# A change to a kernel

A Trainium2 kernel in raw Bass. Each change is traced through the code before it is run; then its result is given, and at the end why.

## The inputs

From the reference program:

~~~python
kernel_name = 'mk_seq_preln_d2_jaxref_r8_88e21c'
~~~

The reference program's inputs, by name, type and shape:

~~~text
L0_attn_x: float32 [16, 256, 128]
L0_attn_W1: float32 [128, 128]
L0_attn_b1: float32 [128]
L0_attn_W2: float32 [128, 16]
L0_attn_b2: float32 [16]
L0_attn_W3: float32 [128, 16]
L0_attn_b3: float32 [16]
L0_attn_A: float32 [128, 16]
L0_ffn_Wr: float32 [128, 9]
L0_ffn_Wg: float32 [9, 128, 352]
L0_ffn_Wu: float32 [9, 128, 352]
L0_ffn_Wd: float32 [9, 352, 128]
L1_attn_Wk: float32 [128, 128]
L1_attn_Wq: float32 [128, 128]
L1_attn_Wv: float32 [128, 128]
L1_attn_Wu: float32 [128, 128]
L1_attn_kln_w: float32 [8]
L1_attn_kln_b: float32 [8]
L1_attn_qln_w: float32 [8]
L1_attn_qln_b: float32 [8]
L1_ffn_centroids: float32 [64, 128]
L1_ffn_expert_biases: float32 [64]
L1_ffn_Ws_up: float32 [128, 64]
L1_ffn_Ws_down: float32 [64, 128]
L1_ffn_W_up: float32 [64, 128, 64]
L1_ffn_W_down: float32 [64, 64, 128]
~~~

## The kernel

This version passes the check below. Parts that the changes do not touch are left out, as marked.

~~~python
from contextlib import ExitStack
import concourse.bass as bass
from concourse import mybir
F32 = mybir.dt.float32
F32R = mybir.dt.float32r
BF16 = mybir.dt.bfloat16
I32 = mybir.dt.int32
ALU = mybir.AluOpType
ACT = mybir.ActivationFunctionType
AX = mybir.AxisListType
ds = bass.ds
P = 128
LN_EPS = 1e-5
BIG = 1.0e30
def apart(eng, passed):
    eng.sem_inc(passed, 1)
class Tickets:
    def __init__(self, eng, sem, base=0):
        self.eng, self.sem, self.base, self.n = eng, sem, base, 0
    def done(self, ins):
        ins.then_inc(self.sem, 1)
        self.n += 1
        return self.n
    def need(self, ticket):
        self.eng.wait_ge(self.sem, self.base + ticket)
    def link(self, ins):
        self.need(self.done(ins))
def bass_two_layers(nc, x, W1, b1, W2, b2, W3, b3, Wr, Wg, Wu, Wd, WkT, WqT, WvT, WuT, kln_w, kln_b, qln_w, qln_b,
                    cent, ebias, Ws_up, Ws_down, W_up, W_down, out):
    B, L, D = x.shape
    T = B * L
    NT = T // P
    N = W2.shape[1]
    M1 = D + 2 * N
    E1, _, I1 = Wg.shape
    JC = -(-I1 // P)
    IP = JC * P
    K1 = 2
    SUB = 4
# ... lines 40 to 48 left out
    with ExitStack() as ctx:
        def sb(name, shape, dt):
            return ctx.enter_context(nc.sbuf_tensor(name, shape, dt))
        def sem(name):
            return ctx.enter_context(nc.semaphore(name))
        ps = ctx.enter_context(nc.psum_tensor("ps", [P, 8, 512], F32))
        bank = [ps[:, i, :] for i in range(8)]
        x_res = sb("x_res", [P, NT, D], F32)
        ident = sb("ident", [P, P], F32)
        eps_c = sb("eps_c", [P, 1], F32)
        RT = 2 * SUB
        NR = NT // RT
# ... lines 61 to 65 left out
        gpi = sb("gpi", [P, NT * K1], I32)
        gps = sb("gps", [P, 2, 2 * K1], I32)
        yg = sb("yg", [P, 4, K1, D], F32)
        first = ExitStack()
        def sb1(name, shape, dt):
            return first.enter_context(nc.sbuf_tensor(name, shape, dt))
# ... lines 72 to 87 left out
        zrow = sb1("zrow", [P, P], F32)
# ... lines 89 to 106 left out
        base = sb1("base", [P, E1], F32)
# ... lines 108 to 139 left out
        E2, F2 = cent.shape[1], W_up.shape[2]
        K2 = 8
        NP2 = E2 * F2 // P
        WC = 512
# ... lines 144 to 157 stand in the diff
        H = 16
        S = D // H
# ... lines 160 to 196 stand in the diff
        nmh = sb2("nmh", [P, 2, H], F32R)
        pt = sb2("pt", [P, 2, 3, 4, P], F32)
        ot = sb2("ot", [P, 2, 4, 2 * P], F32)
        rc = sb2("rc", [P, 2, H], F32)
# ... lines 201 to 211 stand in the diff
        mr = sb("mr", [P, SUB, E2], F32)
        g4 = sb("g4", [P, 6, SUB, E2], F32)
# ... lines 214 to 219 stand in the diff
        hh4 = sb("hh4", [P, 3, TT], F32R)
        hl4 = sb("hl4", [P, 3, TT], F32R)
        oT4 = sb("oT4", [P, TT], F32)
        y4 = sb("y4", [P, 2, SUB, D], F32)
        NU = NP2 + 1
# ... lines 225 to 229 left out
        pool_own, dve_own, act_own = sem("pool_own"), sem("dve_own"), sem("act_own")
        dve_passed, pool_passed = sem("dve_passed"), sem("pool_passed")
# ... lines 232 to 236 left out
        scat = [sem("scat0"), sem("scat1")]
        tails = sem("tails")
        tails_in = sem("tails_in")
# ... lines 240 to 246 left out
        gps_r = sem("batch_rows")
# ... lines 248 to 259 left out
        c_in, c_const, c_w = sem("c_in"), sem("c_const"), sem("c_w")
        act_c, dve_c1, dve_cf = sem("act_c"), sem("dve_c1"), sem("dve_cf")
        xo_r = sem("rows_copied")
        c_mv, c_rs, c_xn, c_xT, c_xh, c_xl, c_z, c_zs, c_cen, c_sq, c_vs, c_rq, c_n, c_wb, c_nh, c_lo, c_dup, c_vp = (
# ... lines 264 to 266 left out
        c_T, c_qT, c_kT, c_S1, c_mx, c_nm, c_T2, c_q2, c_S2, c_P, c_PV, c_OT, c_F1, c_F2, c_F3, c_F4, c_F5, c_F6 = (
# ... lines 268 to 271 left out
        QU = E1 * I1 // (NPIECE // 2 - 1)
        QC = E1 * JC // (NPIECE // 2 - 1)
        stv = std[:, :].rearrange("p (e j d) -> p e j d", e=E1, j=JC)
        stc = std[:, :].rearrange("p (c d) -> p c d", d=D)
        wdf = wd2[:, :, :, :].rearrange("p c h d -> p (c h d)")
        ACT_1, ACT_2, DVE_1, DVE_2 = 5, 1, 22, 28
        SCATTERED = 16 * RT * K1
# ... lines 279 to 284 stand in the diff
        pool_h, u_sg0 = sem("pool_h"), sem("e_silu_shared")
        def rounds(turn):
            for k in range(NR + 1):
                turn(k, k < NR, k > 0)
        def z_of(s):
            return ps[:, 2 + 2 * s:4 + 2 * s, 0:2 * M1].rearrange("p b (a m) -> p b a m", a=2)
# ... lines 291 to 307 left out
                eng.wait_ge(u_hl, t * (NU - NU // 2) + u // 2 + 1)
        def rows(h, n):
            return slice((h % 4) * HW, (h % 4) * HW + n)
        def wait_q2(eng, b, c):
# ... lines 312 to 317 stand in the diff
            return w[:, c, :, :].rearrange("p h s -> p (h s)").unsqueeze(1).broadcast_to([P, 2, D])
        def turns(turn, eng):
            for i in range(-3, B):
                turn(i, i // 2, i % 2, 0 <= i < B, 1 <= i <= B, -1 <= i < B - 1, -2 <= i < B - 2, -3 <= i < B - 3, i < B - 4)
        block = ctx.enter_context(nc.Block())
        @block.sync
        def _(sp_):
            for i in range(4):
                n = NT // 4
                sp_.dma_start(x_res[:, i * n:(i + 1) * n, :], x_tok[:, i * n:(i + 1) * n, :]).then_inc(x_in[i], 16)
            for o, src in ((0, W1), (D, W2), (D + N, W3)):
                sp_.dma_start(w123[:, o:o + src.shape[1]], src).then_inc(small_in, 16)
            for r in range(2):
                for o, src in ((0, b1), (D, b2), (D + N, b3)):
                    n = src.shape[0]
                    sp_.dma_start(bias[:, r, o:o + n],
                                  src.rearrange("(a n) -> a n", a=1).broadcast_to([P, n])).then_inc(small_in, 16)
            sp_.dma_start(wr_s[:, :], Wr).then_inc(small_in, 16)
            for dst, src, arrived in ((stg, Wg, wg_in), (stu, Wu, wu_in)):
                sp_.dma_start(dst[:, :].rearrange("p (e i) -> p e i", e=E1), src.rearrange("e d i -> d e i")).then_inc(arrived, 16)
            for j in range(JC - 1):
                sp_.dma_start(stv[:, :, j, :], Wd[:, j * P:(j + 1) * P, :].rearrange("e p d -> p e d")).then_inc(wd_in, 16)
            sp_.dma_start(stv[0:R1, :, JC - 1, :],
                          Wd[:, (JC - 1) * P:I1, :].rearrange("e p d -> p e d")).then_inc(wd_in, 16)
            def load_block(b, u):
                src = sp_.value_load(blk_src[0:1, ds(b, 1)], min_val=0, max_val=(E1 - 1) * REG + T)
                sp_.dma_start(xb[:, u, :], xs[ds(src, P), :]).then_inc(xb_in[u], 16)
            for u in range(4):
                sp_.sem_inc(ys_out[u], 16)
            def store_block(b, u):
                sp_.wait_ge(yb_r, b + 1)
                sp_.dma_start(ys[ds(b * P, P), :], yb[:, u, :]).then_inc(ys_out[u], 16)
            sp_.wait_ge(tails, 1)
            for e in range(E1):
                first_row = sp_.value_load(tail[0:1, e:e + 1], min_val=0, max_val=(E1 - 1) * REG + T)
                sp_.dma_start(xs[ds(first_row, P), :], zrow[:, :]).then_inc(tails_in, 16)
            sp_.wait_ge(list_ready, 1)
            for s in range(2):
                sp_.wait_ge(scat[s], SCATTERED * (NR // 2))
# ... lines 357 to 362 stand in the diff
                if b >= 2:
                    store_block(b - 2, b - 2)
            with sp_.Fori(1, NBLK // 4 - 1) as it:
                for u in range(4):
                    b = it * 4 + u
                    sp_.wait_ge(xT_r, b + 1)
                    load_block(b + 4, u)
                    store_block(b - 2, (u - 2) % 4)
            for b in range(NBLK - 6, NBLK):
# ... lines 372 to 382 stand in the diff
            sp_.dma_start(ebi[:, :], ebias.rearrange("(a n) -> a n", a=1).broadcast_to([P, E2])).then_inc(sh_in, 16)
            PC = WC // D
            for c in range(NC):
                if c >= 2:
                    sp_.wait_ge(wd_done, c - 1)
                for q in range(PC):
                    pair = (c % (NC // 2)) * PC + q
                    dst = wst[:, c % 2, q * D:(q + 1) * D]
# ... lines 391 to 393 left out
                    else:
                        sp_.dma_start(dst, W_down[2 * pair:2 * pair + 2].rearrange("two f d -> (two f) d")).then_inc(w_in[c % 2], 16)
            for p in range(2):
                sp_.sem_inc(o_out[p], 16)
            for t in range(T // TT):
                sp_.wait_ge(u_y, t + 1)
                sp_.dma_start(out_tok[:, t * SUB:(t + 1) * SUB, :], y4[:, t % 2, :, :]).then_inc(o_out[t % 2], 16)
            for p in range(2):
                sp_.wait_ge(o_out[p], 16 * ((T // TT) // 2 + 1))
        @block.gpsimd
        def _(pool):
# ... lines 405 to 417 left out
            own.done(pool.affine_select(out=ident[:, :], in_=ident[:, :], compare_op=ALU.not_equal, fill=1.0,
                                        base=0, pattern=[[-1, P]], channel_multiplier=1))
            own.done(pool.affine_select(out=trif[:, :], in_=trif[:, :], compare_op=ALU.is_gt, fill=0.0,
                                        base=0, pattern=[[1, P]], channel_multiplier=-1))
# ... lines 422 to 425 left out
            def scatter_round(r):
# ... lines 427 to 429 left out
                for j in range(RT):
                    for c in range(K1):
                        pool.indirect_dma_start(
                            out=xs, out_offset=bass.IndirectOffsetOnAxis(ap=posi[:, r % 2, j, c:c + 1], axis=0),
                            in_=xo[:, r % 2, j, :], in_offset=None).then_inc(scat[r % 2], 16)
            for r in range(NR):
                scatter_round(r)
# ... lines 437 to 449 stand in the diff
                    for c in range(K1):
                        pool.indirect_dma_start(
                            out=yg[:, 2 * p + u, c, :], out_offset=None, in_=ys,
                            in_offset=bass.IndirectOffsetOnAxis(ap=gps[:, p, u * K1 + c:u * K1 + c + 1], axis=0),
# ... lines 454 to 477 stand in the diff
                                       op=ALU.mult).then_inc(c_n, 1)
                    pool.wait_ge(c_n, b * 2 + n)
                    pool.tensor_tensor(nq[:, 1, :, cols], nq[:, 0, :, cols], over_both(lnw, c), op=ALU.mult).then_inc(pool_w, 1)
                    pool.wait_ge(pool_w, b * 2 + n)
                    pool.tensor_tensor(nq[:, 0, :, cols], nq[:, 1, :, cols], over_both(lnb, c), op=ALU.add).then_inc(c_wb, 1)
            def p1_low(b, p):
                if not isinstance(b, int) or b >= 2:
# ... lines 485 to 491 stand in the diff
                                       dst[:, p, :, :, 0:S].bitcast(F32), op=ALU.subtract).then_inc(c_lo, 1)
            def p2_pool(b, p):
                if not isinstance(b, int) or b >= 2:
                    pool.wait_ge(c_PV, (b - 1) * 4)
                    apart(pool, pool_passed)
                pool.tensor_copy(vp[:, p, :, :, 0:S],
                                 zs[:, p, :, 2 * D:3 * D].rearrange("p u (h s) -> p u h s", h=H)).then_inc(c_vp, 1)
            def parts(c, p, loads):
                pool.wait_ge(w_in[p], loads)
                apart(pool, pool_passed)
                pool.tensor_copy(wh[:, ds(c * WC, WC)], wst[:, p, :]).then_inc(pool_h, 1)
                pool.wait_ge(pool_h, c + 1)
                apart(pool, pool_passed)
                pool.tensor_tensor(wl[:, ds(c * WC, WC)], wst[:, p, :], wh[:, ds(c * WC, WC)].bitcast(F32),
                                   op=ALU.subtract).then_inc(wd_done, 1)
            def shared_parts():
                pool.wait_ge(sh_in, 16 * 4)
                for rows_, cols in ((slice(0, P), slice(0, F2)), (slice(0, F2), slice(F2, F2 + D))):
                    pool.tensor_copy(shh[rows_, cols], shf[rows_, cols]).then_inc(sh_done, 1)
                pool.wait_ge(sh_done, 2)
                for rows_, cols in ((slice(0, P), slice(0, F2)), (slice(0, F2), slice(F2, F2 + D))):
                    pool.tensor_tensor(shl[rows_, cols], shf[rows_, cols], shh[rows_, cols].bitcast(F32),
                                       op=ALU.subtract).then_inc(sh_done, 1)
            def expert_rows():
                pool.tensor_tensor(id64[:, :], ident[:, 0:E2], ident[:, E2:2 * E2], op=ALU.add).then_inc(d_const, 1)
# ... lines 517 to 519 left out
                apart(pool, pool_passed)
                pool.tensor_copy(selr[:, :, :], id64[:, :].unsqueeze(2).broadcast_to([P, E2, F2])).then_inc(d_const, 1)
            def pool_turn(i, half, p, E, F, M, P1, G, A):
                if isinstance(i, int) and i == -3:
# ... lines 524 to 532 stand in the diff
                    parts(i, p, (half + 1) * (16 * WC // D))
                if P1:
                    p1_pool(i + 2, p)
                    p1_low(i + 2, p)
# ... lines 537 to 541 left out
            def pool_tile(t, p, before, N, S):
                for u in range(1, NU, 2):
                    pool.wait_ge(u_hh, t * NU + u + 1)
                    apart(pool, pool_passed)
                    pool.tensor_tensor(hl4[:, u % 3, :], h4[:, u % 3, :], hh4[:, u % 3, :].bitcast(F32),
                                       op=ALU.subtract).then_inc(u_hlp, 1)
            tiles_of(pool, pool_tile)
        @block.scalar
        def _(act):
# ... lines 551 to 558 left out
            def copy_T(dst, first_bank, ready, made, n, s):
                act.wait_ge(made, 2 * n + s + 1)
                act.activation(dst[:, s, :, :].rearrange("p k d -> p (k d)"), bank[first_bank + s][:, :],
                               ACT.Copy).then_inc(ready, 1)
            def w_high(k, arrived, n, src, hi):
                act.wait_ge(arrived, 16 * n)
                act.activation(hi, src, ACT.Copy).then_inc(w_hi, 1)
            def act_round(k, one, two):
                own1, own2 = Tickets(act, act_own, k * ACT_1), Tickets(act, act_own2, (k - 1) * ACT_2)
                r = k - 1
                cols, chunks = slice(r * QU, r * QU + QU), slice(r * QC, r * QC + QC)
# ... lines 570 to 589 left out
                if two:
# ... lines 591 to 594 left out
                    for s in range(2):
                        act.activation(xo[:, r % 2, s * SUB:(s + 1) * SUB, :], xm[:, s, :, :], ACT.Copy).then_inc(xo_r, 1)
# ... lines 597 to 602 left out
            def x_hi(b, v):
                act.wait_ge(xT_r, b + 1)
                act.activation(xbh[:, v, :], bank[0][:, 0:D], ACT.Copy).then_inc(xh_r, 1)
# ... lines 606 to 608 left out
            def h_hi(b, v):
                act.wait_ge(hT_r, b + 1)
                act.activation(hh[:, v, :], bank[2 + v][:, 0:IP], ACT.Copy).then_inc(hh_r, 1)
# ... lines 612 to 625 left out
                    x_hi(b + 1, (b + 1) % 2)
                if b < NBLK:
                    silu(b, b % 2)
                h_hi(b - 1, (b - 1) % 2)
# ... lines 630 to 637 stand in the diff
                act.wait_ge(act_d, n + 1)
                act.activation(rstd[:, p, :], lnv[:, p, :], ACT.Exp, scale=-0.5).then_inc(d_rs, 1)
            def x4_T(n, p):
                act.wait_ge(d_T, n + 1)
                act.activation(xnT4[:, :, :].rearrange("p k t -> p (k t)"), x4_bank(n)[:, :], ACT.Copy).then_inc(d_Tc, 1)
# ... lines 643 to 645 left out
            def x4_weights(n, p):
                act.wait_ge(d_cT, n + 1)
                act.activation(cwT[:, p, :], x4_bank(n)[:, :], ACT.Copy).then_inc(d_cw, 1)
            def act_turn(i, half, p, E, F, M, P1, G, A):
                if i == -3:
                    act.preload_act_table_set(TABLE)
                b1, b2 = i + 1, i + 2
                def exp(g):
                    if E:
# ... lines 655 to 657 left out
                        act.activation(pt[:, g % 2, 0:2, :, :].rearrange("p b j k -> p (b j k)"),
                                       ps[:, 0:2, :].rearrange("p b k -> p (b k)"), ACT.Exp).then_inc(c_P, 1)
                        act.activation(pt[:, g % 2, 2, :, :].rearrange("p j k -> p (j k)"), bank[2], ACT.Exp).then_inc(c_P, 1)
                def out_copy(g):
                    if E:
                        act.wait_ge(c_PV, i * 4 + g + 1)
                        act.activation(ot[:, p, g, :], bank[6][:, 0:2 * P], ACT.Copy).then_inc(c_OT, 1)
                def q2_copy(b, c):
                    act.wait_ge(c_T2, 2 * b + c + 1)
                    act.activation(q2T[:, 2 * c:2 * c + 2, :].rearrange("p g t -> p (g t)"), bank[7], ACT.Copy).then_inc(
                        c_q2 if c else c_q2d, 1)
                def z_copy(u):
                    if P1:
# ... lines 671 to 677 stand in the diff
                    if P1:
                        act.wait_ge(c_zs, 2 * b2 + u + 1)
                        act.activation(csq[:, u, :], zs[:, p, u, 0:2 * D], ACT.Square).then_inc(c_sq, 1)
                if M:
                    act.wait_ge(c_T3, b1 + 1)
                    act.activation(kz[rows(0, KR), 1 - p, :, 0, :], two_banks(3, rows(0, KR)), ACT.Copy)
                if P1:
                    act.wait_ge(c_xT, b2 + 1)
                    act.activation(xch[:, :, :], bank[7][:, 0:2 * P].rearrange("p (u t) -> p u t", u=2),
                                   ACT.Copy).then_inc(c_xh, 1)
                if M:
# ... lines 689 to 691 left out
                    act.wait_ge(c_T, b1 + 1)
                    act.activation(qT[:, :, :], two_banks(5, rows(0, P)), ACT.Copy).then_inc(c_qT, 1)
# ... lines 694 to 712 left out
                if P1:
                    act.wait_ge(c_vs, b2 + 1)
                    act.activation(rql[:, :, :], vsm[:, :, :], ACT.Ln, bias=eps_c[:, 0:1], scale=1.0 / S).then_inc(act_c2, 1)
                    act.wait_ge(act_c2, b2 + 1)
                    act.activation(rq[:, :, :], rql[:, :, :], ACT.Exp, scale=-0.5).then_inc(c_rq, 1)
                exp(2)
                if i == B - 1:
# ... lines 720 to 727 stand in the diff
                    act.wait_ge(c_F3, i)
                    act.activation(ooT[:, :, :], bank[7][:, 0:2 * P].rearrange("p (u t) -> p u t", u=2),
                                   ACT.Copy).then_inc(c_F4, 1)
                exp(3)
                if M:
                    q2_copy(b1, 0)
# ... lines 734 to 748 left out
            def e_hi(t, u):
# ... lines 750 to 752 left out
                else:
                    act.wait_ge(u_h, t * NP2 + u)
# ... lines 755 to 758 left out
                act.activation(hh4[r, u % 3, :], h4[r, u % 3, :], ACT.Copy).then_inc(u_hh, 1)
# ... lines 760 to 788 left out
        def _(dve):
# ... lines 790 to 818 left out
            def dve_round(k, one, two):
# ... lines 820 to 891 left out
                cols, chunks = slice((r - 1) * QU, r * QU), slice((r - 1) * QC, r * QC)
# ... lines 893 to 951 left out
                made = times_x(0)
# ... lines 953 to 961 left out
                made = times_x(1)
# ... lines 963 to 1024 left out
            def y_out(b, u, again):
# ... lines 1026 to 1028 left out
                dve.tensor_reduce(yb[:, u, :], bank[1][:, 0:2 * D].rearrange("p (h d) -> p d h", h=2),
                                  axis=AX.X, op=ALU.add).then_inc(yb_r, 1)
# ... lines 1031 to 1053 left out
            def add_rows(b, p, loads):
                for u in range(2):
                    dve.wait_ge(yg_in[2 * p + u], loads)
                for c in range(K1):
                    for u in range(2):
                        t = ds(2 * b + u, 1)
                        if c == 1:
                            dve.wait_ge(x2_half, 2 * b + u + 1)
                        dve.scalar_tensor_tensor(x_res[:, t, :], yg[:, 2 * p + u, c:c + 1, :], wgt[:, t, c],
                                                 x_res[:, t, :], ALU.mult, ALU.add).then_inc(x2_half if c == 0 else x2_r, 1)
# ... lines 1064 to 1078 stand in the diff
                ins = dve.tensor_scalar(dst[:, c, :, :], ln8[:, j, :].unsqueeze(1).broadcast_to([P, H, S]),
                                        scale if c == 0 else 1.0, None, ALU.mult)
                if j % 2:
                    ins.then_inc(c_w, 1)
            def x4_stats(n, p):
                own = Tickets(dve, dve_s, n * DVE_S)
# ... lines 1085 to 1088 left out
            def routing(n, p):
# ... lines 1090 to 1096 left out
                def high():
                    dve.wait_ge(d_Tc, n + 1)
                    apart(dve, dve_passed)
                    own.done(dve.tensor_copy(xh4[:, p, :], flat(xnT4[:, :, :])))
                def low():
                    own.need(1)
                    dve.tensor_tensor(xl4[:, p, :], flat(xnT4[:, :, :]), xh4[:, p, :].bitcast(F32),
                                      op=ALU.subtract).then_inc(d_hl, 1)
                def affinity():
                    dve.wait_ge(d_af, n + 1)
                    dve.tensor_copy(af[:, :, :], x4_bank(n)[:, 0:SUB * E2].rearrange("p (k e) -> p k e", e=E2)).then_inc(d_afc, 1)
# ... lines 1108 to 1133 left out
                def weights():
# ... lines 1135 to 1137 left out
                    dve.tensor_tensor(cs[:, :, E2:2 * E2], g4[:, 5, :, :], cwh[:, :, :].bitcast(F32),
                                      op=ALU.subtract).then_inc(d_cs, 1)
                    assert own.n == DVE_D, own.n
                return [norm, high, low, affinity, biased, largest, replaced, chosen, sigmoid,
                        then(lambda: dve.reciprocal(g4[:, 3, :, :], g4[:, 2, :, :])),
                        then(lambda: dve.tensor_tensor(g4[:, 4, :, :], g4[:, 3, :, :], g4[:, 1, :, :], op=ALU.mult)),
                        then(lambda: dve.tensor_reduce(s4[:, 0, :], g4[:, 4, :, :], axis=AX.X, op=ALU.add)),
                        then(lambda: dve.tensor_scalar(s4[:, 1, :], s4[:, 0, :], 1e-8, None, ALU.add)),
                        then(lambda: dve.reciprocal(s4[:, 2, :], s4[:, 1, :])),
                        then(lambda: dve.tensor_tensor(g4[:, 5, :, :], g4[:, 4, :, :],
# ... lines 1148 to 1153 stand in the diff
                    if F:
                        dve.wait_ge(c_F1, 2 * i - 1 + u)
                        o = bank[7][:, :].rearrange("p (h w) -> p h w", w=HW)
                        dve.reciprocal(rc[:, u, :], o[:, :, S]).then_inc(dve_cf, 1)
                        dve.wait_ge(dve_cf, 2 * i - 1 + u)
                        dve.tensor_tensor(oo[:, u, :].rearrange("p (h s) -> p h s", h=H), o[:, :, 0:S],
                                          rc[:, u, :].unsqueeze(2).broadcast_to([P, H, S]), op=ALU.mult).then_inc(c_F2, 1)
# ... lines 1161 to 1168 stand in the diff
                    hs = slice(8 * c, 8 * c + 8)
                    dve.wait_ge(c_mx, b1 * 4 + 2 * c + 2)
                    dve.tensor_scalar(nmh[:, :, hs], nm[:, :, hs], 0.0, None, ALU.add).then_inc(dve_nm, 1)
                    dve.wait_ge(dve_nm, b1 * 2 + c + 1)
                    dve.tensor_copy(qs[:, 1 - p, :, hs, KS], nmh[:, :, hs].bitcast(F32))
                    dve.tensor_tensor(qs[:, 1 - p, :, hs, KS + 1], nm[:, :, hs], nmh[:, :, hs].bitcast(F32),
                                      op=ALU.subtract).then_inc(c_nm, 1)
# ... lines 1176 to 1187 stand in the diff
                                      xch[:, :, :].bitcast(F32), op=ALU.subtract).then_inc(c_xl, 1)
                if M:
                    for j in range(KA + 1, 4):
                        ins = dve.tensor_copy(kz[rows(j, KR), 1 - p, :, j, :], two_banks(3, rows(j, KR)))
# ... lines 1192 to 1206 left out
                if G:
                    dve.wait_ge(c_rs, b3 + 1)
                    for u in range(2):
                        ins = dve.tensor_scalar(xc[:, u:u + 1, :], x_res[:, ds(b3 * 2 + u, 1), :], cmv[:, u, 0:1],
                                                crs[:, u:u + 1], ALU.subtract, ALU.mult)
                    ins.then_inc(c_xn, 1)
                if P1:
# ... lines 1214 to 1219 stand in the diff
                if i == B - 1:
                    x4_stats(0, 0)
                    dve.wait_ge(c_vp, B)
                    first_norm()
# ... lines 1224 to 1242 left out
                if F:
                    dve.wait_ge(c_F5, i)
                    t = ds((i - 1) * 2, 2)
                    dve.tensor_tensor(x_res[:, t, :], bank[7][:, 0:2 * D].rearrange("p (u d) -> p u d", u=2),
                                      x_res[:, t, :], op=ALU.add).then_inc(c_F6, 1)
# ... lines 1248 to 1302 left out
        def _(pe):
# ... lines 1304 to 1313 left out
            def pe_round(k, one, two):
# ... lines 1315 to 1334 left out
                if two:
                    pe.wait_ge(sl2, r + 1)
                    o = bank[6][:, 16 * SUB:16 * SUB + (RT + 1) * E1]
                    pe.matmul(o[:, 0:RT * E1], tri[:, :], sel[:, :, :].rearrange("p t e -> p (t e)"), start=True, stop=False,
                              skip_group_check=True)
# ... lines 1340 to 1383 left out
            pe.wait_ge(w_hi, 3 * (NR - 1))
            pe.wait_ge(w_lo, 3 * (NR - 1))
# ... lines 1386 to 1388 left out
            for b in range(NBLK + 2):
# ... lines 1390 to 1393 left out
                if b + 1 < NBLK:
                    expert[b + 1] = expert_of(b + 1)
                if 1 <= b <= NBLK:
                    h_T(b - 1, (b - 1) % 2)
# ... lines 1398 to 1404 stand in the diff
                    pe.wait_ge(u_y, free)
                for k in range(SUB):
                    ins = pe.transpose(x4_bank(n)[:, k * P:(k + 1) * P], xm4[:, k, :], ident[:, :])
                ins.then_inc(d_T, 1)
# ... lines 1409 to 1418 left out
            def pe_turn(i, half, p, E, F, M, P1, G, A):
                b1, b2 = i + 1, i + 2
                def turned(src, q, first_bank, groups):
                    for g in groups:
                        o = bank[first_bank + (g - groups[0]) // 2][:, (g % 2) * 2 * P:(g % 2 + 1) * 2 * P]
                        for u in range(2):
                            ins = pe.matmul(o, src[:, q, u, 4 * g:4 * g + 4, :].rearrange("p h w -> p (h w)"),
                                            idr[:, 1 - u:3 - u, :].rearrange("p a k -> p (a k)"),
                                            start=u == 0, stop=u == 1)
# ... lines 1428 to 1435 stand in the diff
                            o = bank[c].rearrange("p (j k) -> p j k", j=2)
                            pe.matmul(o[:, :, 0:P], identb[:, :], msk[:, 1, 0:2, :], start=True, stop=False,
                                      skip_group_check=True)
                            for j in range(2):
                                pe.matmul(o[:, j, :], kz[:, p, g, 2 * c + j, 0:P], q2T[:, g, :], start=False, stop=True,
                                          skip_group_check=True)
                        if g > 0 or i > 0:
                            pe.wait_ge(c_P, (i * 4 + g) * 2)
                        pe.matmul(bank[2], identb[:, :], msk[:, 1, :, :], start=True, stop=False, skip_group_check=True)
                        for j in range(4):
                            ins = pe.matmul(bank[2][:, j * P:(j + 1) * P], kz[:, p, g, j, P:2 * P], q2T[:, g, P:2 * P],
                                            start=False, stop=True, skip_group_check=True)
# ... lines 1448 to 1467 stand in the diff
                    if E:
                        pe.wait_ge(c_P, (i * 4 + g) * 2 + 1)
                        if g == 0:
                            pe.wait_ge(c_vp, i + 1)
                            if M:
                                pe.wait_ge(c_qT, b1 + 1)
# ... lines 1474 to 1498 left out
                def qkv(u):
                    if P1:
                        if u:
                            pe.wait_ge(c_zs, 2 * b2 + 1)
                        else:
                            pe.wait_ge(c_xl, b2 + 1)
                        o = bank[7][:, 0:3 * D]
                        pe.matmul(o, xch[:, u, :], wqh[:, :], start=True, stop=False)
                        pe.matmul(o, xch[:, u, :], wql[:, :], start=False, stop=False)
                        pe.matmul(o, xcl[:, u, :], wqh[:, :], start=False, stop=True).then_inc(c_z, 1)
# ... lines 1509 to 1522 stand in the diff
                    if not isinstance(i, int) or i > 0:
                        pe.wait_ge(c_F6, i)
                    elif i > -2:
                        pe.wait_ge(c_zs, 2 * b2)
# ... lines 1527 to 1531 left out
                if M:
                    if not isinstance(i, int) or i > 0:
                        pe.wait_ge(c_OT, i * 4)
                    pe.wait_ge(c_dup, b1 * 2 + 2)
                    pe.wait_ge(c_lo, b1 * 2 + 2)
                    turned(qs, 1 - p, 5, range(4)).then_inc(c_T, 1)
# ... lines 1538 to 1696 left out
    for i, (shape, dtype) in enumerate(_OUTS):
# ... lines 1698 to 1703 left out
~~~

## The check

Each version is built for the chip and then run in the instruction-level simulator with its race detector on. The run must end, and the outputs must be finite and agree with the reference within bounds. A version can fail by a data race, a semaphore race, a deadlock, NaN or inf, wrong values, a read of memory that it has not written, or a refusal by the build. The simulator fills memory that was never written with NaN and refuses most reads of bytes that still belong to an earlier tile. The race detector takes semaphore waits and drains, with what follows from them, as order. Queue order serves between TensorE's matmuls and transposes, except in the row-tile case below; on another engine it does not order a compute instruction's write after an earlier compute instruction's read, whatever the distance. It also counts as data races, when nothing orders them, two engines on one PSUM bank and 32-partition quadrant, reads included; two matmuls from different row tiles of one tiling mode into one bank and quadrant; and two Pool instructions in which different Q7 cores both read or both write the same 16 partitions, the cores being counted from each operand's start partition. A wait on an engine's compute instruction covers its earlier compute instructions. Most reads of SBUF or PSUM bytes last written under another tensor's name are refused, padding included.

## Change 1, to the kernel above

~~~diff
--- before.py
+++ after.py
@@ -144,14 +144,16 @@
         TT = 4 * P
         NC = (E2 * F2 + NP2 * D) // WC
         assert NC == B and 2 * F2 == P
-        wh = sb("wh", [P, E2 * F2 + NP2 * D], F32R)
-        wl = sb("wl", [P, E2 * F2 + NP2 * D], F32R)
-        wst = sb("wst", [P, 2, WC], F32)
-        shf = sb("shf", [P, F2 + D], F32)
-        shh = sb("shh", [P, F2 + D], F32R)
-        shl = sb("shl", [P, F2 + D], F32R)
-        cen_s = sb("cen_s", [P, E2], F32)
-        ebi = sb("ebi", [P, E2], F32)
+        def high(name, shape, dt):
+            return ctx.enter_context(nc.sbuf_tensor(name, shape, dt, side="right"))
+        wh = high("wh", [P, E2 * F2 + NP2 * D], F32R)
+        wl = high("wl", [P, E2 * F2 + NP2 * D], F32R)
+        wst = high("wst", [P, 2, WC], F32)
+        shf = high("shf", [P, F2 + D], F32)
+        shh = high("shh", [P, F2 + D], F32R)
+        shl = high("shl", [P, F2 + D], F32R)
+        cen_s = high("cen_s", [P, E2], F32)
+        ebi = high("ebi", [P, E2], F32)
         attn = ExitStack()
         def sb2(name, shape, dt):
             return attn.enter_context(nc.sbuf_tensor(name, shape, dt))
@@ -160,37 +162,37 @@
         HW = 32
         KA, QA = 2, 2
         KS = 3 * S
+        KR = KS + 2
         wqkv = sb2("wqkv", [P, 3 * D], F32)
         wqh = sb2("wqh", [P, 3 * D], F32R)
         wql = sb2("wql", [P, 3 * D], F32R)
-        ln8 = sb2("ln8", [P, 4, S], F32)
         lnw = sb2("lnw", [P, 2, H, S], F32)
         lnb = sb2("lnb", [P, 2, H, S], F32)
+        ln8 = sb2("ln8", [P, 4, S], F32)
+        ms = sb2("ms", [P, 2 * H], F32)
+        ks = sb2("ks", [P, 2, 2, H, HW], F32R)
+        qs = sb2("qs", [P, 2, 2, H, HW], F32R)
+        idr = sb2("idr", [P, 3, P], F32R)
+        xc = sb2("xc", [P, 2, D], F32)
+        xch = sb2("xch", [P, 2, P], F32R)
+        xcl = sb2("xcl", [P, 2, P], F32R)
+        zs = sb2("zs", [P, 2, 2, 3 * D], F32)
+        kz = sb2("kz", [P, 2, 4, 4, 2 * P], F32R)
+        vp = sb2("vp", [P, 2, 2, H, S + 1], F32)
+        identb = sb2("identb", [P, P], BF16)
+        mskf = sb2("mskf", [P, 2, P], F32)
+        msk = sb2("msk", [P, 2, 4, P], BF16)
+        wuT = sb2("wuT", [P, D], F32)
         cst = sb2("cst", [P, 2, 6], F32)
         cmv = sb2("cmv", [P, 2, 2], F32)
         cln = sb2("cln", [P, 2], F32)
         crs = sb2("crs", [P, 2], F32)
-        xc = sb2("xc", [P, 2, D], F32)
-        xch = sb2("xch", [P, 2, P], F32R)
-        xcl = sb2("xcl", [P, 2, P], F32R)
-        zs = sb2("zs", [P, 2, 2, 3 * D], F32)
-        ms = sb2("ms", [P, 2 * H], F32)
         csq = sb2("csq", [P, 2, 2 * D], F32)
         vsm = sb2("vsm", [P, 2, 2 * H], F32)
         rql = sb2("rql", [P, 2, 2 * H], F32)
         rq = sb2("rq", [P, 2, 2 * H], F32)
         nq = sb2("nq", [P, 2, 2, 2 * D], F32)
-        ks = sb2("ks", [P, 2, 2, H, HW], F32R)
         qT = sb2("qT", [P, 4, 2 * P], F32R)
-        KR = KS + 2
-        kz = sb2("kz", [P, 2, 4, 4, 2 * P], F32R)
-        identb = sb2("identb", [P, P], BF16)
-        idr = sb2("idr", [P, 3, P], F32R)
-        mskf = sb2("mskf", [P, 2, P], F32)
-        msk = sb2("msk", [P, 2, 4, P], BF16)
-        qs = sb2("qs", [P, 2, 2, H, HW], F32R)
-        wuT = sb2("wuT", [P, D], F32)
-        vp = sb2("vp", [P, 2, 2, H, S + 1], F32)
         q2T = sb2("q2T", [P, 4, 2 * P], F32R)
         id64 = sb2("id64", [P, E2], F32)
         nm = sb2("nm", [P, 2, H], F32)
@@ -201,11 +203,8 @@
         oo = sb2("oo", [P, 2, D], F32)
         ooT = sb2("ooT", [P, 2, P], F32)
         attn.close()
-        xh4 = sb("xh4", [P, 2, TT], F32R)
-        xl4 = sb("xl4", [P, 2, TT], F32R)
-        cwT = sb("cwT", [P, 2, TT], F32R)
+        xm4 = sb("xm4", [P, SUB, D], F32)
         xnT4 = sb("xnT4", [P, SUB, P], F32)
-        xm4 = sb("xm4", [P, SUB, D], F32)
         af = sb("af", [P, SUB, E2], F32)
         bi = sb("bi", [P, SUB, E2], F32)
         m8 = sb("m8", [P, SUB, 8], F32)
@@ -214,6 +213,9 @@
         s4 = sb("s4", [P, 3, SUB], F32)
         cwh = sb("cwh", [P, SUB, E2], F32R)
         cs = sb("cs", [P, SUB, 2 * E2], F32)
+        xh4 = sb("xh4", [P, 2, TT], F32R)
+        xl4 = sb("xl4", [P, 2, TT], F32R)
+        cwT = sb("cwT", [P, 2, TT], F32R)
         selr = sb("selr", [P, E2, F2], F32R)
         sg4 = sb("sg4", [P, 3, TT], F32)
         h4 = sb("h4", [P, 3, TT], F32)
@@ -279,6 +281,7 @@
         DVE_S, DVE_D = 4, 19
         c_q2d, c_kz, c_T3 = sem("q2_T_copied_dve"), sem("k_T_spread"), sem("k_T")
         act_own2, dve_own2 = sem("act_own2"), sem("dve_own2")
+        k_first = sem("first_k_rows")
         dve_ln = sem("dve_ln")
         pool_w, act_c2, dve_nm = sem("pool_w"), sem("act_c2"), sem("dve_nm")
         u_hlp = sem("e_hl_pool")
@@ -312,6 +315,8 @@
             eng.wait_ge(c_q2 if c else c_q2d, b + 1)
         def two_banks(b, r):
             return ps[r, b:b + 2, :].rearrange("p a (g t) -> p (a g) t", g=2)
+        def scores_q_bank(i, g):
+            return 0 if i < 0 and g % 2 else 3
         def heads4(v, c):
             return v[:, :, c * D:(c + 1) * D].rearrange("p u (h s) -> p u h s", h=H)
         def over_both(w, c):
@@ -357,6 +362,11 @@
             sp_.wait_ge(tails_in, 16 * E1)
             for b in range(4):
                 load_block(b, b)
+            for j, w in enumerate((WqT, WkT, WvT)):
+                sp_.dma_start(wqkv[:, j * D:(j + 1) * D], w).then_inc(c_in, 16)
+            sp_.dma_start(wuT[:, :], WuT).then_inc(c_in, 16)
+            for j, w in enumerate((qln_w, kln_w, qln_b, kln_b)):
+                sp_.dma_start(ln8[:, j, :], w.rearrange("(a n) -> a n", a=1).broadcast_to([P, S])).then_inc(c_in, 16)
             for b in range(4):
                 sp_.wait_ge(xT_r, b + 1)
                 load_block(b + 4, b)
@@ -372,11 +382,6 @@
                 store_block(b, b % 4)
             for u in range(4):
                 sp_.wait_ge(ys_out[u], 16 * (NBLK // 4 + 1))
-            for j, w in enumerate((WqT, WkT, WvT)):
-                sp_.dma_start(wqkv[:, j * D:(j + 1) * D], w).then_inc(c_in, 16)
-            sp_.dma_start(wuT[:, :], WuT).then_inc(c_in, 16)
-            for j, w in enumerate((qln_w, kln_w, qln_b, kln_b)):
-                sp_.dma_start(ln8[:, j, :], w.rearrange("(a n) -> a n", a=1).broadcast_to([P, S])).then_inc(c_in, 16)
             sp_.dma_start(shf[:, 0:F2], Ws_up).then_inc(sh_in, 16)
             sp_.dma_start(shf[0:F2, F2:F2 + D], Ws_down).then_inc(sh_in, 16)
             sp_.dma_start(cen_s[:, :], cent).then_inc(sh_in, 16)
@@ -437,13 +442,43 @@
             pool.wait_ge(tails, 1)
             pool.memset(hb[:, :, :], 0.0).then_inc(consts, 1)
             pool.wait_ge(gp_r, 1)
+            pool.wait_ge(tails_in, 16 * E1)
+            for s in range(2):
+                pool.wait_ge(scat[s], SCATTERED * (NR // 2))
+            own = Tickets(pool, pool_own, own.n)
+            own.done(pool.memset(identb[:, :], 0.0))
+            own.done(pool.memset(mskf[:, :, :], 0.0))
+            own.done(pool.memset(ks[:, :, :, :, :].bitcast(F32), 0.0))
+            own.done(pool.memset(qs[:, :, :, :, :].bitcast(F32), 0.0))
+            own.done(pool.memset(kz[:, 0, :, :, :].bitcast(F32), 0.0))
+            own.done(pool.memset(kz[:, 1, :, :, :].bitcast(F32), 0.0))
+            own.done(pool.memset(vp[:, :, :, :, S:S + 1], 1.0))
+            own.done(pool.memset(idr[:, 0, :].bitcast(F32), 0.0))
+            own.done(pool.memset(idr[:, 2, :].bitcast(F32), 0.0))
+            own.done(pool.tensor_copy(idr[:, 1, :], ident[:, :]))
+            own.need(own.n)
+            own.done(pool.affine_select(out=identb[:, :], in_=identb[:, :], compare_op=ALU.not_equal, fill=1.0,
+                                        base=0, pattern=[[-1, P]], channel_multiplier=1))
+            own.done(pool.affine_select(out=mskf[:, 0, :], in_=mskf[:, 0, :], compare_op=ALU.is_ge, fill=-BIG,
+                                        base=0, pattern=[[-1, P]], channel_multiplier=1))
+            own.done(pool.affine_select(out=mskf[:, 1, :], in_=mskf[:, 1, :], compare_op=ALU.is_ge, fill=-BIG,
+                                        base=0, pattern=[[1, P]], channel_multiplier=-1))
+            own.done(pool.memset(ks[:, :, :, :, KS:KS + 2].bitcast(F32), 1.0))
+            own.need(own.n)
+            for which in range(2):
+                for j in range(4):
+                    own.done(pool.tensor_copy(msk[:, which, j, :], mskf[:, which, :]))
+            for b in range(2):
+                pool.tensor_copy(gps[:, b, :], gpi[:, b * 2 * K1:(b + 1) * 2 * K1]).then_inc(gps_r, 1)
+            own.need(own.n)
+            pool.sem_inc(c_const, 1)
             for u in range(4):
                 pool.wait_ge(ys_out[u], 16 * (NBLK // 4 + 1))
             def gather(b, p):
-                if not isinstance(b, int) or b >= 2:
+                if b >= 2:
                     pool.wait_ge(x2_r, 2 * b - 2)
                     apart(pool, pool_passed)
-                pool.tensor_copy(gps[:, p, :], gpi[:, ds(b * (2 * K1), 2 * K1)]).then_inc(gps_r, 1)
+                    pool.tensor_copy(gps[:, p, :], gpi[:, ds(b * (2 * K1), 2 * K1)]).then_inc(gps_r, 1)
                 pool.wait_ge(gps_r, b + 1)
                 apart(pool, pool_passed)
                 for u in range(2):
@@ -454,24 +489,12 @@
                         ).then_inc(yg_in[2 * p + u], 16)
             gather(0, 0)
             gather(1, 1)
-            own = Tickets(pool, pool_own, own.n)
-            own.done(pool.memset(identb[:, :], 0.0))
-            own.done(pool.memset(mskf[:, :, :], 0.0))
-            own.done(pool.memset(ks[:, :, :, :, :].bitcast(F32), 0.0))
-            own.done(pool.memset(vp[:, :, :, :, S:S + 1], 1.0))
-            own.need(own.n)
-            own.done(pool.affine_select(out=identb[:, :], in_=identb[:, :], compare_op=ALU.not_equal, fill=1.0,
-                                        base=0, pattern=[[-1, P]], channel_multiplier=1))
-            own.done(pool.affine_select(out=mskf[:, 0, :], in_=mskf[:, 0, :], compare_op=ALU.is_ge, fill=-BIG,
-                                        base=0, pattern=[[-1, P]], channel_multiplier=1))
-            own.done(pool.affine_select(out=mskf[:, 1, :], in_=mskf[:, 1, :], compare_op=ALU.is_ge, fill=-BIG,
-                                        base=0, pattern=[[1, P]], channel_multiplier=-1))
-            own.done(pool.memset(ks[:, :, :, :, KS:KS + 2].bitcast(F32), 1.0))
-            own.need(own.n)
-            pool.sem_inc(c_const, 1)
             def p1_pool(b, p):
                 pool.wait_ge(c_rq, b + 1)
-                for n, c in ((1, 1), (2, 0)):
+                if b == 0:
+                    for made in (c_n, pool_w, c_wb):
+                        pool.sem_inc(made, 1)
+                for n, c in ((2, 0),) if b == 0 else ((1, 1), (2, 0)):
                     cols = slice(c * D, (c + 1) * D)
                     pool.tensor_tensor(heads4(nq[:, 0, :, :], c), heads4(zs[:, p, :, :], c),
                                        rq[:, :, c * H:(c + 1) * H].unsqueeze(3).broadcast_to([P, 2, H, S]),
@@ -485,7 +508,9 @@
                     pool.wait_ge(c_T2, 2 * b - 2)
                     apart(pool, pool_passed)
                     pool.memset(qs[:, p, :, :, KS:KR].bitcast(F32), 0.0)
-                for n, dst, c, o in ((1, ks, 1, S), (2, qs, 0, 2 * S)):
+                if b == 0:
+                    pool.sem_inc(c_lo, 1)
+                for n, dst, c, o in ((2, qs, 0, 2 * S),) if b == 0 else ((1, ks, 1, S), (2, qs, 0, 2 * S)):
                     pool.wait_ge(c_nh, b * 2 + n)
                     apart(pool, pool_passed)
                     pool.tensor_tensor(dst[:, p, :, :, o:o + S], heads4(nq[:, 0, :, :], c),
@@ -524,9 +549,6 @@
                     return
                 if A:
                     gather(i + 4, p)
-                if isinstance(i, int) and i == -2:
-                    for zeros in (qs[:, :, :, :, :], kz[:, 0, :, :, :], kz[:, 1, :, :, :]):
-                        pool.memset(zeros.bitcast(F32), 0.0).then_inc(c_const, 1)
                 if M:
                     p2_pool(i + 1, 1 - p)
                 if E:
@@ -630,8 +652,8 @@
             act.wait_ge(c_in, 16 * 8)
             act.wait_ge(c_cen, 1)
             act.activation(wqh[:, :], wqkv[:, :], ACT.Copy).then_inc(c_w, 1)
-            act.activation(idr[:, 1, :], ident[:, :], ACT.Copy).then_inc(c_w, 1)
-            act.wait_ge(c_w, 6)
+            act.wait_ge(c_w, 4)
+            act.wait_ge(c_const, 1)
             def x4_rstd(n, p):
                 act.wait_ge(d_mv, n + 1)
                 act.activation(lnv[:, p, :], mv[:, p, :, 1], ACT.Ln, bias=eps_c[:, 0:1]).then_inc(act_d, 1)
@@ -671,7 +693,10 @@
                         act.wait_ge(c_z, 2 * b2 + u + 1)
                         act.activation(zs[:, p, u, :], bank[7][:, 0:3 * D], ACT.Copy).then_inc(c_zs, 1)
                 def doubled(n, dst, c, again):
-                    act.wait_ge(c_wb, b2 * 2 + n)
+                    if b2 == 0 and n == 1:
+                        act.wait_ge(k_first, 3)
+                    else:
+                        act.wait_ge(c_wb, b2 * 2 + n)
                     act.activation(dst[:, p, :, :, 0:S], heads4(nq[:, 0, :, :], c), ACT.Copy).then_inc(c_nh, 1)
                     act.activation(dst[:, p, :, :, again:again + S], heads4(nq[:, 0, :, :], c), ACT.Copy).then_inc(c_dup, 1)
                 def squares(u):
@@ -720,8 +745,6 @@
                     x4_exp(0, 0)
                     x4_rstd(1, 1)
                 out_copy(2)
-                if isinstance(i, int) and i == -2:
-                    act.wait_ge(c_const, 4)
                 if P1:
                     doubled(1, ks, 1, 2 * S)
                 if F:
@@ -1064,15 +1087,14 @@
             for u in range(4):
                 dve.wait_ge(ys_out[u], 16 * (NBLK // 4 + 1))
             dve.sem_inc(c_F6, 1)
-            dve.memset(idr[:, 0, :].bitcast(F32), 0.0)
-            dve.memset(idr[:, 2, :].bitcast(F32), 0.0).then_inc(c_w, 1)
+            dve.wait_ge(c_const, 1)
             dve.wait_ge(c_in, 16 * 8)
             own = Tickets(dve, dve_c1)
             wqk = wqkv[:, 0:2 * D].rearrange("p (g s) -> p g s", s=S)
             own.link(dve.tensor_reduce(ms[:, :], wqk, axis=AX.X, op=ALU.add))
             dve.scalar_tensor_tensor(wqk, ms[:, :].unsqueeze(2).broadcast_to([P, 2 * H, S]), -1.0 / S, wqk,
                                      ALU.mult, ALU.add).then_inc(c_cen, 1)
-            dve.wait_ge(c_w, 3)
+            dve.wait_ge(c_w, 1)
             dve.tensor_tensor(wql[:, :], wqkv[:, :], wqh[:, :].bitcast(F32), op=ALU.subtract).then_inc(c_w, 1)
             scale = 1.0 / float(S) ** 0.5
             for j, (dst, c) in enumerate(((lnw, 0), (lnw, 1), (lnb, 0), (lnb, 1))):
@@ -1148,6 +1170,19 @@
                                                        s4[:, 2, :].unsqueeze(2).broadcast_to([P, SUB, E2]), op=ALU.mult)),
                         then(lambda: dve.tensor_scalar(cwh[:, :, :], g4[:, 5, :, :], 0.0, None, ALU.add)),
                         weights]
+            def first_keys():
+                cols = slice(D, 2 * D)
+                dve.wait_ge(c_rq, 1)
+                dve.tensor_tensor(heads4(nq[:, 0, :, :], 1), heads4(zs[:, 0, :, :], 1),
+                                  rq[:, :, H:2 * H].unsqueeze(3).broadcast_to([P, 2, H, S]), op=ALU.mult).then_inc(k_first, 1)
+                dve.wait_ge(k_first, 1)
+                dve.tensor_tensor(nq[:, 1, :, cols], nq[:, 0, :, cols], over_both(lnw, 1), op=ALU.mult).then_inc(k_first, 1)
+                dve.wait_ge(k_first, 2)
+                dve.tensor_tensor(nq[:, 0, :, cols], nq[:, 1, :, cols], over_both(lnb, 1), op=ALU.add).then_inc(k_first, 1)
+                dve.wait_ge(c_nh, 1)
+                apart(dve, dve_passed)
+                dve.tensor_tensor(ks[:, 0, :, :, S:2 * S], heads4(nq[:, 0, :, :], 1), ks[:, 0, :, :, 0:S].bitcast(F32),
+                                  op=ALU.subtract).then_inc(k_first, 1)
             def dve_turn(i, half, p, E, F, M, P1, G, A):
                 b1, b2 = i + 1, i + 2
                 def attended(u):
@@ -1161,8 +1196,9 @@
                 def maxima(g):
                     if M:
                         dve.wait_ge(c_S1, b1 * 4 + g + 1)
-                        for u, o in ((0, bank[3].rearrange("p (j k) -> p j k", j=4)),
-                                     (1, ps[:, 4:6, :].rearrange("p b (j k) -> p (b j) k", j=2))):
+                        f = scores_q_bank(i, g)
+                        for u, o in ((0, bank[f].rearrange("p (j k) -> p j k", j=4)),
+                                     (1, ps[:, f + 1:f + 3, :].rearrange("p b (j k) -> p (b j) k", j=2))):
                             ins = dve.tensor_reduce(nm[:, u, 4 * g:4 * g + 4], o, axis=AX.X, op=ALU.max, negate=True)
                         ins.then_inc(c_mx, 1)
                 def place_maxima(c):
@@ -1176,12 +1212,6 @@
                 if M:
                     dve.wait_ge(c_T3, b1 + 1)
                     dve.tensor_copy(kz[rows(KA, KR), 1 - p, :, KA, :], two_banks(3, rows(KA, KR)))
-                if isinstance(i, int) and i == -2:
-                    dve.wait_ge(c_const, 1)
-                    for which in range(2):
-                        for j in range(4):
-                            ins = dve.tensor_copy(msk[:, which, j, :], mskf[:, which, :])
-                    ins.then_inc(c_w, 1)
                 if P1:
                     dve.wait_ge(c_xh, b2 + 1)
                     dve.tensor_tensor(xcl[:, :, :], bank[7][:, 0:2 * P].rearrange("p (u t) -> p u t", u=2),
@@ -1214,6 +1244,8 @@
                     dve.wait_ge(c_sq, b2 * 2 + 2)
                     dve.tensor_reduce(vsm[:, :, :], csq[:, :, :].rearrange("p u (g s) -> p u g s", s=S),
                                       axis=AX.X, op=ALU.add).then_inc(c_vs, 1)
+                if i == -2:
+                    first_keys()
                 maxima(1)
                 if M:
                     place_maxima(0)
@@ -1398,7 +1430,8 @@
                 if b >= 2:
                     down(b - 2, b % 2, expert.pop(b - 2))
             pe.wait_ge(c_in, 16 * 8)
-            pe.wait_ge(c_w, 6)
+            pe.wait_ge(c_w, 4)
+            pe.wait_ge(c_const, 1)
             def x4_turned(n, free):
                 pe.wait_ge(d_xn, n + 1)
                 if free is not None:
@@ -1428,8 +1461,10 @@
                     return ins
                 def scores_k(g):
                     if E:
-                        if g > 0 or not isinstance(i, int) or i > 0:
+                        if g > 0 or i > 0:
                             pe.wait_ge(c_P, (i * 4 + g) * 2 - 1)
+                        else:
+                            pe.wait_ge(c_mx, 4)
                         if g % 2 == 0:
                             wait_q2(pe, i, g // 2)
                         for c in range(2):
@@ -1448,20 +1483,22 @@
                         ins.then_inc(c_S2, 1)
                 def scores_q(g):
                     if M:
+                        f = scores_q_bank(i, g)
                         if g > 0:
-                            pe.wait_ge(c_mx, b1 * 4 + g)
+                            if i >= 0 or g >= 2:
+                                pe.wait_ge(c_mx, b1 * 4 + g - (1 if i < 0 else 0))
                         else:
                             pe.wait_ge(c_qT, b1 + 1)
                             pe.wait_ge(c_kz, b1 + 1)
                             pe.wait_ge(c_kT, b1 + 1)
-                        pe.matmul(bank[3], identb[:, :], msk[:, 0, :, :], start=True, stop=False, skip_group_check=True)
-                        pe.matmul(bank[3].rearrange("p (j k) -> p j k", j=4), qT[:, g, 0:P], kz[:, 1 - p, g, :, 0:P],
+                        pe.matmul(bank[f], identb[:, :], msk[:, 0, :, :], start=True, stop=False, skip_group_check=True)
+                        pe.matmul(bank[f].rearrange("p (j k) -> p j k", j=4), qT[:, g, 0:P], kz[:, 1 - p, g, :, 0:P],
                                   start=False, stop=True, skip_group_check=True)
                         for c in range(2):
-                            o = bank[4 + c].rearrange("p (j k) -> p j k", j=4)
+                            o = bank[f + 1 + c].rearrange("p (j k) -> p j k", j=4)
                             pe.matmul(o[:, 1:4:2, :], identb[:, :], msk[:, 0, 0:2, :], start=True, stop=False,
                                       skip_group_check=True)
-                            ins = pe.matmul(bank[4 + c].rearrange("p (j k) -> p j k", j=2), qT[:, g, P:2 * P],
+                            ins = pe.matmul(bank[f + 1 + c].rearrange("p (j k) -> p j k", j=2), qT[:, g, P:2 * P],
                                             kz[:, 1 - p, g, 2 * c:2 * c + 2, :], start=False, stop=True, skip_group_check=True)
                         ins.then_inc(c_S1, 1)
                 def values(g):
@@ -1509,14 +1546,13 @@
                 def with_maxima(q, b, c):
                     pe.wait_ge(c_nm, 2 * b + c + 1)
                     turned(qs, q, 7, (2 * c, 2 * c + 1)).then_inc(c_T2, 1)
-                if isinstance(i, int) and i == -1:
-                    pe.wait_ge(c_const, 1)
-                    pe.wait_ge(c_w, 7)
                 if M:
                     pe.wait_ge(c_dup, b1 * 2 + 1)
-                    pe.wait_ge(c_lo, b1 * 2 + 1)
-                    if not isinstance(i, int) or i > -1:
-                        pe.wait_ge(c_mx, b1 * 4)
+                    if i == -1:
+                        pe.wait_ge(k_first, 4)
+                    else:
+                        pe.wait_ge(c_lo, b1 * 2 + 1)
+                        pe.wait_ge(c_mx, b1 * 4 if i > 0 else 3)
                     turned(ks, 1 - p, 3, range(4)).then_inc(c_T3, 1)
                 if P1:
                     pe.wait_ge(c_xn, b2 + 1)
~~~

### Trace

1. The hunks, in order.
   - Allocation: `wh`…`ebi` go to `side="right"`, the attention tensors are reordered, and `xh4`, `xl4`, `cwT` move behind `cs`.
   - Semaphores and banks: `k_first` is new, and `scores_q_bank` gives bank 0 or 3.
   - SP: eight `c_in` loads move ahead of the expert blocks.
   - Pool: constants move ahead of the `ys_out` waits and now include `idr`, `msk`, `qs`, `kz` and two `gps` rows. `p1_pool` and `p1_low` skip n=1 for b=0, and the i=-2 memsets go.
   - ACT: the `idr` copy goes, `c_w` 6 becomes 4, a `c_const` wait is added, and `doubled` waits `k_first`.
   - DVE: the `idr` memsets and `msk` copies go, `first_keys` arrives, and `maxima` uses bank `f`.
   - PE: waits on `c_w`, `c_const`, `c_mx` and `k_first` change.

2. Layout. With D=128, H=16, S=8: `wqkv`, `wqh`, `wql` fill 0–4608 of the attention area. `lnw`, `lnb`, `ln8`, `ms` run to 6912, `ks` to 15104, `qs` to 23296, `idr` to 24832, and `xc`, `xch`, `xcl` to 27904. `zs` runs to 34048, `kz` to 66816, and `vp`, `identb`, `mskf`, `msk`, `wuT` to 72960. These are the ones touched before the experts end. Tensor sizes are unchanged, so no total grows.

3. Can the early writes hit live bytes of the routing phase? SP loads `wqkv`, `wuT`, `ln8` after `list_ready`, all of `scat` and `tails_in`. Pool writes after `tails`, `gp_r`, `tails_in` 16*E1 and both `scat` totals, so `zrow` and `xo` are finished with. Pool does not wait `list_ready`. Which first-phase tensors lie at these offsets, and what precedes `gp_r` on DVE, are left out; the printed lines show no overlap with a live reader.

4. Late overlay. `xm4` takes 0–2048, `xnT4` to 4096, `af` and `bi` to 6144, then `g4` and `cs` up to about 16.5 KB, `xh4` to about 20.6 KB, `xl4` to about 24.7 KB and `cwT` to about 28.8 KB. `first_norm` follows `dve.wait_ge(c_vp, B)`. Pool's last `lnw`/`lnb` reads (p1_pool(B-1), turn B-3) precede the last `c_vp` (turn B-2) in its queue. The last PE read of `ks` gives `c_T3`, which DVE waits before its `kz` copy. `xnT4` and `xh4` come after `d_T`, a PE increment; the Trainium skill's PSUM and TensorE pages state that matmuls start and complete in program order, so earlier PE reads of `wqh` and of `qs` issued before it are done. `selr` begins at the same offset as before, since the same tensors precede it; it lay over part of `kz` before and does so now. Its wait is in left-out lines.

5. Pool constants. `idr[:, 0]`, `[:, 1]`, `[:, 2]` are disjoint. `affine_select` on `identb` and `mskf`, and the ones at `ks[KS:KS+2]`, follow `own.need(own.n)`. `msk` copies follow a second `need`. A third precedes `pool.sem_inc(c_const, 1)`. DVE, ACT and PE each wait `c_const` 1 before using any of these. F32R tiles are zeroed through a bitcast, and `idr[:, 1]` is a plain copy into SBUF. All operands are in SBUF, legal for Pool.

6. `gps`: two copies give `gps_r` 2; `gather(0)` waits 1, `gather(1)` waits 2. `gather(2)` at i=-2 copies after `x2_r` 2 and waits 3. The loop is a Python `range(-3, B)`, so `b >= 2` compares integers.

7. `c_w`: ACT `wqh` 1, DVE waits 1, `wql` 2, j=1 and j=3 make 4. ACT and PE wait 4. `c_in` totals 3+1+4 = 8 increments of 16. Every visible higher wait (6, 7, and `c_const` 4) is removed, so nothing hangs there.

8. `first_keys` runs at i=-2, p=0, b2=0. DVE waits `c_rq` 1, produced by ACT after its `c_w` 4 wait, so `lnw` and `lnb` are visible to DVE without trusting queue order. Its first three operations step `k_first` 1, 2, 3 with waits of 1 and 2 between. ACT's `doubled(1)` waits 3 and raises `c_nh` and `c_dup` to 1. DVE waits `c_nh` 1, subtracts into `ks[S:2S]`, and makes `k_first` 4. ACT's second copy writes 2S:3S, disjoint. Could ACT need something DVE issues later? Between `c_rq` and `doubled(1)` the printed calls `exp(2)` and `out_copy(2)` are empty at i=-2, so no circle shows.

9. Pool at b=0 adds 1 to `c_n`, `pool_w`, `c_wb`, and its n=2 operations bring each to 2. The waits for 2 need both increments, so neither alone can satisfy them. `c_lo` becomes 1 then 2; PE at i=-1 replaces `c_lo` 1 by `k_first` 4 and still waits `c_lo` 2 for `qs`. Pool writes `nq` columns 0–127 while DVE writes 128–255, so they are disjoint. For b=1 Pool rewrites columns 128–255 after `c_rq` 2, which follows `c_vs` 2, a DVE instruction behind `first_keys`; a wait covers earlier instructions. That write-after-read is closed.

10. Banks at i=-1: g=0 uses 3–5, g=1 uses 0–2, g=2 uses 3–5 after `c_mx` 1, g=3 uses 0–2 after `c_mx` 2. `maxima` picks the same `f`. Does g=1 without a wait meet another engine in banks 0–2? Scores for E do not run at i=-1. The printed expert readers, DVE `y_out` on bank 1 and ACT `x_hi` and `h_hi` on banks 0 and 2–3, precede the `c_w` increments that PE awaited.

11. At i=0, `scores_k(0)` writes banks 0–2 after the added `c_mx` 4, so `maxima(3)` is done. `turned(ks)` at i=0 writes banks 3–4 after `c_mx` 3, where the last reader of 3–5 was g=2, the third increment. `turned(qs)` into 5–6 follows in the queue. From g=1 at i=0 the wait is 4+g, as before. At i=1 `b1*4` is 8, covering g=3 in 3–5. The counts agree.

12. Forecast: every printed counter and bank closes. The riskiest new access is Pool's early memsets over the first-phase area, closed by `pool.wait_ge(scat[s], SCATTERED * (NR // 2))` with `tails_in` and `gp_r`, as far as printed lines reach. A data race with a left-out routing reader is the chief remaining chance. The version is expected to pass.

Verdict before the run: it passes the check (chance of passing: 73 in 100).

### Result

The version passed the check. It also gave the right result on a Trainium2 chip.

## Why change 1 passed

A near version failed with a data race:

~~~text
RaceCondition: Single-core race (core 0)
WRITE(ks) without proper synchronization with prior op READ(zrow) that updates tails_in to 144, but this WRITE only waited on tails_in >= 0. The prior op is SDMA packets on HWDGE queue of SP (qSPDynamicHW) engines 0,1,2,3,4,5,6,7,8,9,10,11,12,13,14,15 (#27 on engine 0).
Prior Instruction I-201 :  SP DMACopy out=[dt.float32@xs_set:R[SP_tmp_199][[128, 128], [1, 128]], R64[SP_bcreg1_lo:SP_bcreg1_hi]] in=[dt.float32@zrow_set:[[128, 128], [1, 128]], R64[SP_bcreg1_lo:SP_bcreg1_hi]] queue=qSPDynamicHW mode=Copy oob_is_err=True cce_op=AluOpType.bypass single_packet=False ant_dge_precooked=True  update:S[tails_in]+=16
[cut]
~~~

From that version to this one:

~~~diff
--- before.py
+++ after.py
@@ -443,4 +443,7 @@
             pool.memset(hb[:, :, :], 0.0).then_inc(consts, 1)
             pool.wait_ge(gp_r, 1)
+            pool.wait_ge(tails_in, 16 * E1)
+            for s in range(2):
+                pool.wait_ge(scat[s], SCATTERED * (NR // 2))
             own = Tickets(pool, pool_own, own.n)
             own.done(pool.memset(identb[:, :], 0.0))
~~~

The easiest place to break is Pool's early constant block. It moved ahead of `pool.wait_ge(ys_out[u], 16 * (NBLK // 4 + 1))` and now writes `ks`, `qs`, `kz` and other attention tensors while the routing phase may still hold those bytes. In the kernel before the change, the memsets came after that `ys_out` wait; SP issues its first `load_block` only after `sp_.wait_ge(tails_in, 16 * E1)`, so full `ys_out` counts imply the tail stores had landed.

Here the protection is explicit: `pool.wait_ge(tails_in, 16 * E1)` and `pool.wait_ge(scat[s], SCATTERED * (NR // 2))`. The near version lacks exactly these three lines. Its message names the pair: WRITE(ks) against SP's DMA READ(zrow), which raises `tails_in` to 144, with the write having waited only on `tails_in >= 0`. `pool.wait_ge(tails, 1)` does not help, since it comes before the stores' completion.

The deciding rule is the Trainium skill's DMA page: a DMA is finished only when its completion semaphore has its full count. The `scat` waits likewise cover the scatters reading `xo`; no run shows that pair failing alone (not run). The other new orders, `k_first` and the `c_mx` counts on banks 0–5, also hold.

The trace in hindsight. The forecast was right. Step 3 decided it: it names the `tails_in` 16*E1 and `scat` waits and concludes that `zrow` and `xo` are finished with, which is the pair the near version's message shows for `zrow`. One sentence of step 2 is false: not all the tensors it lists are touched before the experts end. DVE waits the full `ys_out` counts before it writes `ms`, `lnw` and `lnb` and before the `c_cen` that ACT's `wqh` needs, so these, and `wql`, `xc`, `xch`, `xcl` and `zs` after them, are first written later; the early writes are SP's loads of `wqkv`, `wuT` and `ln8` and Pool's constants. The forecast does not rest on that sentence. Step 3 rested on left-out lines for other first-phase tensors and for what precedes `gp_r`; step 4 left `selr`'s wait to left-out lines, and step 8 judged the absence of a cycle from the printed calls only. The pass settles those doubts for the checker, and the correct chip run shows no harm there.

To carry over. When initialisation is moved ahead of a late wait into memory shared with an earlier phase, list every DMA still reading those bytes and check that the writing engine waits for each one's full completion count, itself or through an engine that has waited for it, not for the signal that let the DMA start.
